# A change to a kernel

A Trainium2 kernel in raw Bass. Each change is traced through the code before it is run; then its result is given, and at the end why.

## The inputs

From the reference program:

~~~python
kernel_name = 'mk_adaln_d1_jaxref_r8_e8f9ed'
~~~

The reference program's inputs, by name, type and shape:

~~~text
L0_attn_x: float32 [8, 256, 128]
L0_attn_W_qkv: float32 [384, 128]
L0_attn_W_o: float32 [128, 128]
L0_ffn_W1: float32 [128, 512]
L0_ffn_b1: float32 [512]
L0_ffn_W2: float32 [512, 128]
L0_ffn_b2: float32 [128]
L0_ffn_ln_gamma: float32 [128]
L0_ffn_ln_beta: float32 [128]
L0_ffn_Wr: float32 [128, 8]
L0_ffn_br: float32 [8]
L0_c: float32 [8, 128]
L0_wmod: float32 [128, 768]
~~~

## The kernel

This version passes the check below. Parts that the changes do not touch are left out, as marked.

~~~python
from contextlib import ExitStack
import math
import numpy as np
import concourse.bass as bass
from concourse import mybir
F32 = mybir.dt.float32
BF16 = mybir.dt.bfloat16
U32 = mybir.dt.uint32
ALU = mybir.AluOpType
ACT = mybir.ActivationFunctionType
AX = mybir.AxisListType
P = 128
B, S, D = 8, 256, 128
NH, HD = 16, 8
NBLK = S // P
FF = 512
NC = FF // P
NE = 8
G = 4
HG = NH // G
NPART = 3
R_PROD = NPART * NPART * HD
R_BIAS = 6
# ... lines 24 to 34 stand in the diff
EPS = 1e-5
ROTS = 4
# ... lines 37 to 46 stand in the diff
W1_STEP, W2_STEP = 31, 35
B1_STEP, B1_USE = 0, 36
FFN_STEP = E_LAG + B * G
FIRST_STEP = B * G + 1
# ... lines 51 to 59 stand in the diff
        def sem(name):
            return ctx.enter_context(nc.semaphore(name))
        x_all = sb("x_all", [P, B, NBLK, D])
# ... lines 63 to 68 stand in the diff
        woTg = sb("woTg", [P, B, D])
        w1_sb = sb("w1_sb", [P, FF])
        w2_sb = sb("w2_sb", [P, NC, D])
        w1p = sb("w1p", [P, FF])
        w2p = sb("w2p", [P, NC, D])
        w1a = sb("w1a", [P, FF])
        w2a = sb("w2a", [P, FF])
# ... lines 76 to 86 left out
        c_in = sb("c_in", [B, D])
# ... lines 88 to 99 left out
        part8 = sb("part8", [P, 2, 6, S], BF16)
        resid = sb("resid", [P, 2, S])
        Qs = sb("Qs", [R_E, ROTS, NH, S], BF16)
        Ks = sb("Ks", [R_E, ROTS, NH, S], BF16)
        Vx = sb("Vx", [P, 4, NBLK, NH, 32])
        nmax = sb("nmax", [P, 2, NBLK, NH])
        nmT = sb("nmT", [NH, 2, R_MAX, S], BF16)
        PT = sb("PT", [P, 2, 3, HG * P])
        U = sb("U", [P, 2, S])
# ... lines 109 to 116 stand in the diff
        cand = sb("cand", [P, 4], U32)
        nxt = sb("nxt", [P, 4], U32)
        probe = sb("probe", [P, NBITS + 1, 4], U32)
        nm1 = sb("nm1", [P, B * NBLK])
        n2 = sb("n2", [P, 4, D])
        h2 = sb("h2", [P, NPAIR, 4, D])
# ... lines 123 to 132 left out
        esum = sb("esum", [P, 4])
        esum1 = sb("esum1", [P, 4])
        pr = sb("pr", [P, 2, 2, 4])
        hid = sb("hid", [P, 2, NC, 4 * P])
        yt = sb("yt", [P, 2, 4, D])
        ob = sb("ob", [P, 2, 4, D])
        b2a = sb("b2a", [P, D])
        b2t = sb("b2t", [P, D])
        b2m = sb("b2m", [P, 2, P], BF16)
        rmask = hid.rearrange("p a c t -> p (a c t)").bitcast(BF16).rearrange("p (m k c t) -> p m k c t", m=2, k=2, c=NC)[:, 1]
        rtmp = sb("rtmp", [P, NC])
        yt_flat = yt.rearrange("p a i d -> p (a i d)")
        wqkv_in = yt_flat[:, 0:3 * D].rearrange("p (j d) -> p j d", j=3)
        wo_in = yt_flat[:, 3 * D:4 * D]
        wmod_sb = ob.rearrange("p a i d -> p (a i d)")[:, 0:6 * D]
        rows = lgT.rearrange("e (r d) -> e r d", r=4)
        rowt = n2[0:B, 0:2, :]
        beta_w = n2[:, 2, :]
        b1a = b1_bc
# ... lines 152 to 164 stand in the diff
                 "b1abs_done", "b1m_done", "b1rank", "b2m_done", "b2rank", "b2p_done", "dve_self", "pool_self", "act_self"]
        q = {n: sem(n) for n in names}
        part_w = [sem(f"part_w{i}") for i in range(2)]
        stack_in = [sem(f"stack_in{i}") for i in range(ROTS)]
        rows_in = [sem(f"rows_in{i}") for i in range(ROW_DMAS)]
        stored = [sem(f"stored{i}") for i in range(2)]
        mrow_in = [sem(f"mrow_in{i}") for i in range(2)]
# ... lines 172 to 174 left out
        ROT = lambda b: b % ROTS
        def batch_at(t, offset):
            k = t - offset
            return k // G if k % G == 0 and 0 <= k // G < B else None
# ... lines 179 to 181 left out
        def sel_bit(t):
            return t if 0 <= t < NBITS else None
        SETS = {}
        count = 0
# ... lines 186 to 191 left out
        def _(sp):
            sp.dma_start(c_in[:, :], c).then_inc(q["c_in"], 16)
            sp.dma_start(x_all[:, 0], x[0].rearrange("(i p) d -> p i d", p=P)).then_inc(x_in[0], 16)
            sp.dma_start(wmod_sb[:, :], wmod).then_inc(q["wmod_in"], 16)
            sp.dma_start(x_all[:, 1], x[1].rearrange("(i p) d -> p i d", p=P)).then_inc(x_in[1], 16)
            sp.dma_start(w1_sb[:, :], w1).then_inc(q["w1_in"], 16)
            sp.dma_start(w2_sb[:, :, :], w2.rearrange("(c p) d -> p c d", p=P)).then_inc(q["w2_in"], 16)
            sp.dma_start(x_all[:, 2], x[2].rearrange("(i p) d -> p i d", p=P)).then_inc(x_in[2], 16)
            sp.dma_start(b1_bc[:, :], b1.partition_broadcast(P)).then_inc(q["bc_in"], 16)
            sp.dma_start(b2_bc[:, :], b2.partition_broadcast(P)).then_inc(q["bc_in"], 16)
            sp.dma_start(vecs[0:NC, :], b1.rearrange("(c p) -> c p", p=P)).then_inc(q["vec_in"], 16)
            for r, vec in enumerate((b2, gamma, beta)):
                sp.dma_start(vecs[NC + r:NC + r + 1, :], vec.rearrange("(a n) -> a n", a=1)).then_inc(q["vec_in"], 16)
# ... lines 205 to 210 stand in the diff
                sp.wait_ge(q["rows_out"], 16)
                for i in range(ROW_DMAS):
                    bs = slice(i * B // ROW_DMAS, (i + 1) * B // ROW_DMAS)
                    sp.dma_start(rows_bc[:, bs].rearrange("p b r d -> p (b r d)"),
                                 rows_dram[bs].rearrange("b r d -> (b r d)").partition_broadcast(P)).then_inc(rows_in[i], 16)
            def stack(b):
                i = b % 2
                sp.wait_ge(q["split_done"], b + 1)
                sp.dma_start(parts_dram[b, 0:6].rearrange("s p t -> p s t"), part8[:, i]).then_inc(part_w[i], 16)
                sp.dma_start(parts_dram[b, 6:8].rearrange("s p t -> p s t"), part8[:, i, 3:5]).then_inc(part_w[i], 16)
# ... lines 221 to 237 stand in the diff
                if b is not None:
                    stack(b)
                    if b == 1:
                        load_rows()
            for p in range(NPAIR - 1):
                sp.wait_ge(q["ob_done"], p + 1)
                sp.dma_start(out[2 * p:2 * p + 2].rearrange("b (i t) d -> t (b i) d", t=P), ob[:, p % 2]).then_inc(stored[p % 2], 16)
            for k in range(2):
                sp.wait_ge(q["ob_done"], NPAIR + k)
                sp.dma_start(out[B - 2 + k].rearrange("(i t) d -> t i d", t=P),
                             ob[:, (NPAIR - 1) % 2, NBLK * k:NBLK * (k + 1)]).then_inc(stored[(NPAIR - 1) % 2], 16)
            sp.wait_ge(stored[0], 16 * 2)
            sp.wait_ge(stored[1], 16 * 3)
# ... lines 251 to 256 stand in the diff
            gp.memset(beta_w[:, :], 1.0).then_inc(q["pool_set"], 1)
            for col, k in enumerate((K_STAT - 1, P * FF - K_STAT,
                                     2 * (P * FF - K_STAT) - P * FF, 2 * (K_STAT - 1) - P * FF)):
                gp.memset(ktab[:, col:col + 1], float(k)).then_inc(q["pool_set"], 1)
            def rstd(n0, n1_, k):
                gp.wait_ge(q["ln_stat"], k)
                gp.tensor_scalar(ve1[:, n0:n1_], mv1[:, n0:n1_, 1], EPS, None, op0=ALU.add).then_inc(q["pool_self"], 1)
                gp.tensor_scalar(nm1[:, n0:n1_], mv1[:, n0:n1_, 0], -1.0, None, op0=ALU.mult).then_inc(q["neg_mean"], 1)
                gp.wait_ge(q["pool_self"], k)
                gp.tensor_tensor(rs1[:, n0:n1_], ve1[:, n0:n1_], mhalf[:, n0:n1_], op=ALU.pow).then_inc(q["ln_rstd"], 1)
            def normal(b):
                gp.wait_ge(q["neg_mean"], b + 1)
                gp.wait_ge(q["ln_rstd"], b + 1)
                if b >= 2:
                    gp.wait_ge(q["t_done"], b - 1)
                for i in range(NBLK):
                    k = 2 * b + i
                    last = gp.tensor_scalar(n1[:, b % 2, i, :], x_all[:, b, i, :], nm1[:, k:k + 1], rs1[:, k:k + 1],
                                            op0=ALU.add, op1=ALU.mult)
                last.then_inc(q["n1_done"], 1)
            def lower_parts(b):
                i = b % 2
                gp.wait_ge(q["res_done"], b + 1)
                if b >= 2:
                    gp.wait_ge(part_w[i], 32 * (b // 2))
                gp.tensor_copy(part8[:, i, 1:5:3, :], resid[:, :, :]).then_inc(q["mid_done"], 1)
                gp.wait_ge(q["mid_done"], b + 1)
                gp.tensor_tensor(part8[:, i, 2:6:3, :], resid[:, :, :], part8[:, i, 1:5:3, :], op=ALU.subtract).then_inc(q["split_done"], 1)
            def gate(b):
                if b == 0:
                    gp.wait_ge(q["pe_set"], 6)
                gp.wait_ge(rows_in[b * ROW_DMAS // B], 16)
                gp.tensor_tensor(woTg[:, b, :], woT[:, :], rows_bc[:, b, 0, :], op=ALU.mult).then_inc(q["wog_done"], 1)
            own = [B]
            def deviation(ready, p, ve, mv, rs, done):
                ks = slice(4 * p, 4 * p + 4)
                own[0] += 1
                gp.wait_ge(q[ready], p + 1)
                gp.tensor_scalar(ve[:, ks], mv[:, ks, 1], EPS, None, op0=ALU.add).then_inc(q["pool_self"], 1)
                gp.wait_ge(q["pool_self"], own[0])
                gp.tensor_tensor(rs[:, ks], ve[:, ks], mhalf[:, ks], op=ALU.pow).then_inc(q[done], 1)
# ... lines 298 to 301 left out
            def c_exp(p):
                gp.wait_ge(q["logit_done"], p + 1)
                gp.tensor_tensor(ex[:, :, :], eul[:, :, :], lg[:, :, :], op=ALU.pow).then_inc(q["ex_done"], 1)
# ... lines 305 to 316 stand in the diff
                    gp.tensor_scalar(rmask[:, k % 2, k // 2], b1a[:, :], colsa[:, k // 2:k // 2 + 1], None,
                                     op0=(ALU.is_gt, ALU.is_lt)[k % 2]).then_inc(q["b1m_done"], 1)
            for t in range(T_FIRST, T_END):
                b, g, e = lagged(t, E_LAG)
                if b is not None:
                    for j in range(3):
                        gp.wait_ge(q["exp_done"], 3 * e + j + 1)
                        if j == 0:
                            v = PT[:, e % 2, 0].rearrange("p (h q) -> p h q", h=HG)
                        else:
# ... lines 327 to 338 stand in the diff
                if 0 <= t - WO_STEP < B:
                    gate(t - WO_STEP)
                if 0 <= t - B1_STEP < NC:
# ... lines 342 to 353 left out
        def _(act):
            act.dma_start(ident[:, :], ident_c).then_inc(q["ident_in"], 16)
            act.dma_start(wqkv_in[:, :, :], w_qkv.rearrange("(j p) d -> p j d", p=P)).then_inc(q["qkvw_in"], 16)
            act.dma_start(wo_in[:, :], w_o).then_inc(q["qkvw_in"], 16)
            act.wait_ge(q["pe_set"], 1)
            act.activation(c_e[:, :], psQ[:, 0:B], ACT.Exp, scale=-1.0).then_inc(q["act_set"], 1)
            for b in range(3, B):
                act.dma_start(x_all[:, b], x[b].rearrange("(i p) d -> p i d", p=P)).then_inc(x_in[b], 16)
            act.wait_ge(q["w1_in"], 16)
            act.activation(w1a[:, :], w1_sb[:, :], ACT.Abs).then_inc(q["act_set"], 1)
            act.wait_ge(q["w2_in"], 16)
            act.activation(w2a[:, :], w2_sb.rearrange("p c d -> p (c d)"), ACT.Abs).then_inc(q["act_set"], 1)
            def exp_unit(t, j):
                b, g, e = lagged(t, E_LAG)
                if b is None:
                    return
                u = 3 * e + j
                act.wait_ge(q["e_done"], u + 1)
# ... lines 372 to 384 stand in the diff
                    act.wait_ge(q["f1_done"], 4 * 2 * (p - 1))
                    act.wait_ge(q["lgT_done"], p - 1)
                act.activation(h2T[:, p % 2], (psE[1] if p else psX)[:, :], ACT.Copy).then_inc(q["h2T_done"], 1)
            def c_act_l(p):
# ... lines 389 to 391 left out
                act.activation(lgT[:, :], (psE[1] if p else psX)[0:NE, :], ACT.Copy).then_inc(q["lgT_out"], 1)
            def gelus(n):
                p, w = n // 2, n % 2
                for ch in range(NC):
                    act.wait_ge(q["f1_done"], 4 * n + ch + 1)
                    if n >= 2 and ch == 0:
                        act.wait_ge(q["f2_done"], n - 1)
                    if n == 1 and ch == 0:
                        act.wait_ge(q["b1p_done"], 1)
                    bias = b1p[:, ch:ch + 1] if w else cols[:, ch:ch + 1]
# ... lines 402 to 407 stand in the diff
                    if b:
# ... lines 409 to 421 stand in the diff
                    act.wait_ge(q["t_done"], b + 1)
                    if b >= 2:
# ... lines 424 to 426 left out
                    act.activation(h1T[:, b % 2], psQ[:, 0:S], ACT.Identity, scale=modT[:, 1, b:b + 1],
                                   bias=modT[:, 0, b:b + 1]).then_inc(q["h1_done"], 1)
                b = batch_at(t, AT_QK)
                if b is not None:
# ... lines 431 to 433 left out
                    act.activation(part8[:, b % 2, 0:4:3, :], psQ.rearrange("p (a t) -> p a t", a=2),
                                   ACT.Copy).then_inc(q["hi_done"], 1)
                b = batch_at(t, AT_V)
                if b is not None:
                    act.wait_ge(q["v_done"], b + 1)
                    if b == 0:
                        act.wait_ge(q["pool_set"], POOL_SETS)
                    if b >= 4:
                        act.wait_ge(q["pv_done"], G * (b - 3))
# ... lines 443 to 456 stand in the diff
                    c_act_l(0)
                if t == FFN_STEP:
# ... lines 459 to 465 left out
        def _(pe):
            mm = nc.tensor.matmul
            tr = nc.tensor.transpose
            pe.wait_ge(q["c_in"], 16)
            pe.wait_ge(q["ident_in"], 16)
            tr(psQ[:, 0:B], c_in[:, :], ident[0:B, 0:B]).then_inc(q["pe_set"], 1)
            pe.wait_ge(q["qkvw_in"], 32)
            for j in range(3):
                tr(psS[0][:, j * P:(j + 1) * P], wqkv_in[:, j, :], ident[:, :])
            tr(psS[0][:, 3 * P:4 * P], wo_in[:, :], ident[:, :]).then_inc(q["pe_set"], 1)
            pe.wait_ge(q["dve_set"], SETS["silu"])
            pe.wait_ge(q["wmod_in"], 16)
# ... lines 478 to 480 left out
            mm(psE[1][0:B, 0:512], c_s[:, :], wmod_sb[:, 2 * D:6 * D], start=True, stop=True).then_inc(q["pe_set"], 1)
            def vectors():
                pe.wait_ge(q["vec_in"], 16 * 6)
                tr(psS[1][:, 0:NC + 3], vecs[:, :], ident[0:NC + 3, 0:NC + 3]).then_inc(q["pe_set"], 1)
            def router_sums():
                pe.wait_ge(q["pool_set"], POOL_SETS)
                pe.wait_ge(q["dve_set"], SETS["beta"])
                mm(psO[:, 0:NE], beta_w[:, :], wrg[:, :], start=True, stop=True)
                mm(psO[:, NE:2 * NE], woTg[:, 0, :], wr_sb[:, :], start=True, stop=True).then_inc(q["pe_set"], 1)
            def s_unit(t, j):
                b, g, m = lagged(t, 0)
                if b is None:
# ... lines 493 to 499 stand in the diff
                if u >= 2:
                    pe.wait_ge(q["max_done"], u - 1)
                if j == 0:
                    mm(bank[:, :], mask5[:, HG, :], mask5[:, 0:HG, :].rearrange("p h k -> p (h k)"), start=True, stop=False, skip_group_check=True)
                    for i in range(HG):
                        h = HG * g + i
                        last = mm(bank[:, i * P:(i + 1) * P], Qs[0:R_S, r, h, 0:P], Ks[0:R_S, r, h, 0:P],
                                  start=False, stop=True, skip_group_check=True)
                else:
                    mm(bank.rearrange("p (h k) -> p h k", h=2)[:, :, P:S], mask5[:, HG, :], mask5[:, 0:2, :],
                       start=True, stop=False, skip_group_check=True)
                    for i in range(2):
                        h = HG * g + 2 * (j - 1) + i
                        last = mm(bank[:, i * S:(i + 1) * S], Qs[0:R_S, r, h, P:S], Ks[0:R_S, r, h, :],
                                  start=False, stop=True, skip_group_check=True)
                last.then_inc(q["s_done"], 1)
            def e_unit(t, j):
                b, g, e = lagged(t, E_LAG)
                if b is None:
                    return
                u, r, bank = 3 * e + j, ROT(b), psE[(3 * e + j) % 2]
                if g == 0 and j == 0:
                    pe.wait_ge(mrow_in[b % 2], 32 * (b // 2 + 1))
                if u >= 2:
                    pe.wait_ge(q["exp_done"], u - 1)
                if j == 0:
                    for i in range(HG):
                        h = HG * g + i
                        last = mm(bank[:, i * P:(i + 1) * P], Ks[0:R_E, r, h, P:S], Qs[0:R_E, r, h, P:S],
                                  start=True, stop=True, skip_group_check=True)
                else:
                    for i in range(2):
                        h = HG * g + 2 * (j - 1) + i
                        last = mm(bank[:, i * S:(i + 1) * S], Ks[0:R_E, r, h, 0:P], Qs[0:R_E, r, h, :],
                                  start=True, stop=True, skip_group_check=True)
                last.then_inc(q["e_done"], 1)
            def pv(t):
                b, g, e = lagged(t, E_LAG + 1)
                if b is None:
                    return
                pe.wait_ge(q["sel_done"], 3 * e + 3)
                if g == 0:
                    pe.wait_ge(q["v_out"], b + 1)
                if e:
# ... lines 544 to 550 stand in the diff
                    h = HG * g + i
                    mm(psO[32 * i:32 * i + 32, 0:S], Vx[:, b % 4, 0, h, :],
                       PT[:, e % 2, 1 + i // 2, (i % 2) * S:(i % 2 + 1) * S], start=True, stop=False,
                       skip_group_check=True)
                for i in range(HG):
                    h = HG * g + i
                    last = mm(psO[32 * i:32 * i + 32, P:S], Vx[:, b % 4, 1, h, :], pt0[:, i, :],
                              start=False, stop=True, skip_group_check=True)
                last.then_inc(q["pv_done"], 1)
            def ut(t):
                b, g, e = lagged(t, E_LAG + 1)
                if b is None:
                    return
                pe.wait_ge(q["u_done"], e + 1)
                if e:
                    pe.wait_ge(q["a_done"], e)
                b = batch_at(t, AT_OT)
                if b is not None:
                    pe.wait_ge(q["at_out"], b + 1)
                b = batch_at(t, AT_Y)
                if b is not None:
                    pe.wait_ge(q["x2_done"], b + 1)
                for i in range(NBLK):
                    last = tr(psU[:, i * P:(i + 1) * P], U[:, e % 2, i * P:(i + 1) * P], ident[:, :])
                last.then_inc(q["ut_done"], 1)
            free_x = [None]
            def claim_x(reader):
                if free_x[0]:
                    pe.wait_ge(*free_x[0])
                free_x[0] = reader
# ... lines 581 to 600 left out
            def f1(n, chunks=range(NC)):
# ... lines 602 to 607 left out
                for ch in chunks:
                    k = NC * n + ch
                    if k < 2:
                        pe.wait_ge(q["max_done"], 3 * G * B)
                    elif k == 2:
                        pe.wait_ge(q["v_out"], B)
                    elif k == 3:
                        pe.wait_ge(q["exp_done"], 3 * G * B)
                    else:
                        pe.wait_ge(q["gelu_done"], k - NF + 1)
                    mm(psF[k % NF][:, :], wt[:, ch * P:(ch + 1) * P], h2T[:, p % 2], start=True, stop=True).then_inc(q["f1_done"], 1)
            def f2(n):
# ... lines 620 to 627 left out
                for i in range(4):
                    if n == 2 * NPAIR - 1 and i == 2:
                        last.then_inc(q["f2_done"], 1)
                        claim_x(None)
                        bank = psX
                    for ch in range(NC):
# ... lines 634 to 657 stand in the diff
                b = batch_at(t, AT_OT)
                if b is not None:
                    pe.wait_ge(q["a_done"], G * (b + 1))
                    for i in range(NBLK):
# ... lines 662 to 669 stand in the diff
                    pe.wait_ge(q["at_out"], b + 1)
                    pe.wait_ge(q["a_done"], min(t - E_LAG - 1, B * G))
# ... lines 672 to 691 stand in the diff
                    if b == 0:
                        pe.wait_ge(q["dve_set"], SETS["silu"])
                    else:
                        pe.wait_ge(q["v_out"], b)
                    for i in range(NBLK):
                        last = tr(psQ[:, i * P:(i + 1) * P], n1[:, b % 2, i, :], ident[:, :])
# ... lines 698 to 705 left out
                if b is not None:
                    pe.wait_ge(q["res_done"], b + 1)
# ... lines 708 to 712 left out
                if t == VEC_STEP + 1:
# ... lines 714 to 716 left out
                    mm(psX[:, 0:2 * P], ones_b[:, :], b2m.rearrange("p a d -> p (a d)"), start=True, stop=True).then_inc(q["b2rank"], 1)
                if t == B1_USE:
                    pe.wait_ge(q["b1m_done"], 2 * NC)
# ... lines 720 to 750 left out
        def _(v):
# ... lines 752 to 804 left out
            def router_constants():
                v.wait_ge(q["pe_set"], 6)
                ds(ve.tensor_copy(gsum[:, 0:NE], psO[:, 0:NE]))
                ds(ve.tensor_tensor(gsum[:, NE:2 * NE], psO[:, NE:2 * NE], br_bc[:, :], op=ALU.add))
                v.wait_ge(q["pool_set"], POOL_SETS)
            def first_cand():
                v.wait_ge(q["act_set"], 3)
# ... lines 812 to 824 stand in the diff
            def next_cand(n):
                bit = NBITS - 1 - n
                v.wait_ge(q["cond_done"], n + 1)
                v.wait_ge(q["nxt_done"], n + 1)
                ve.scalar_tensor_tensor((cand if bit else cur)[:, :], cond[:, :], bit, nxt[:, :], op0=ALU.logical_shift_left,
                                        op1=ALU.bitwise_or).then_inc(q["cand_done"], 1)
            def after_next(n):
                ve.tensor_tensor(nxt[:, :], cand[:, :], probe[:, n + 2, :], op=ALU.bitwise_xor).then_inc(q["nxt_done"], 1)
            def maxima(t, j):
                b, g, m = lagged(t, 0)
                if b is None:
                    return
                if g == 0 and j == 0 and b >= 2:
                    v.wait_ge(q["nmT_done"], b - 1)
                v.wait_ge(q["s_done"], 3 * m + j + 1)
                bank = psS[(3 * m + j) % 2]
                if j == 0:
                    ve.tensor_reduce(nmax[:, b % 2, 0, HG * g:HG * (g + 1)], bank.rearrange("p (h k) -> p h k", h=HG),
                                     axis=AX.X, op=ALU.max, negate=True).then_inc(q["max_done"], 1)
                else:
                    h = HG * g + 2 * (j - 1)
                    ve.tensor_reduce(nmax[:, b % 2, 1, h:h + 2], bank.rearrange("p (h k) -> p h k", h=2),
                                     axis=AX.X, op=ALU.max, negate=True).then_inc(q["max_done"], 1)
# ... lines 848 to 912 left out
            def combine(n):
# ... lines 914 to 920 left out
                for k, (bank, blocks) in enumerate(pieces):
# ... lines 922 to 928 left out
                    if w:
# ... lines 930 to 937 left out
                        ve.tensor_tensor(ob[:, p % 2, bs], yt[:, 1, bs], xp[:, bs], op=ALU.add).then_inc(q["ob_done"], 1)
            def find_tiers(a, top, bot):
                t0, t1 = msk[:, 0], msk[:, 1]
                v.wait_ge(q["cand_done"], NBITS + 1)
# ... lines 942 to 944 left out
            def perturb(w, dst):
                then_self(ve.scalar_tensor_tensor(dst, w, 0.8, msk[:, 1], op0=ALU.mult, op1=ALU.mult))
                ve.tensor_tensor(dst, dst, w, op=ALU.add).then_inc(q["pert_done"], 1)
            def tiers(low, high, w, dst, tmp, k, done):
# ... lines 949 to 952 left out
                ve.tensor_tensor(dst, dst, w, op=ALU.add).then_inc(q[done], 1)
            def bias_sizes():
                v.wait_ge(q["bc_in"], 32)
# ... lines 956 to 960 left out
            def b2_masks():
                then_self(absolute(b2a[:, :], b2_bc[:, :]))
                for k, op in enumerate((ALU.is_gt, ALU.is_lt)):
                    last = ve.tensor_scalar(b2m[:, k], b2a[:, :], colsa[:, NC:NC + 1], None, op0=op)
                last.then_inc(q["b2m_done"], 1)
            def perturb_b2():
                v.wait_ge(q["b2rank"], 1)
# ... lines 968 to 981 stand in the diff
                    ve.tensor_tensor(x_all[:, b], x_all[:, b], psU[:, 0:S].rearrange("p (i d) -> p i d", i=NBLK),
                                     op=ALU.add).then_inc(q["x2_done"], 1)
                b = batch_at(t, AT_SPLIT)
                if b is not None:
                    i = b % 2
                    v.wait_ge(q["hi_done"], b + 1)
                    if b:
# ... lines 989 to 1005 stand in the diff
                    pu = psU[:, 0:S].rearrange("p (i h r) -> p i h r", i=NBLK, h=HG)
# ... lines 1007 to 1018 stand in the diff
                    make_rows()
                if t == VEC_STEP:
# ... lines 1021 to 1054 left out
def bf16_bits(a):
    return (np.ascontiguousarray(a, np.float32).view(np.uint32) >> 16).astype(np.uint16)
def probes():
    bits = [1 << (NBITS - 1 - n) for n in range(NBITS)]
    p = np.array([[b, b, b - 1, b - 1] for b in bits], np.uint32)
    flips = [p[n + 1] ^ p[n + 2] for n in range(NBITS - 2)] + [p[NBITS - 1]]
    return np.concatenate([p[0:2], np.array(flips, np.uint32)]).reshape(-1)
def constants():
    rest = slopes()
    sp = []
    for _ in range(3):
        part = (rest.view(np.uint32) & 0xFFFF0000).view(np.float32)
        sp.append(part)
        rest = rest - part
    pos = np.arange(S, dtype=np.float32)
    kc = np.ones((R_BIAS + R_MAX, NH, S), np.float32)
    qc = np.zeros((R_BIAS, NH, S), np.float32)
    for i in range(3):
        kc[i] = sp[i][:, None]
# ... lines 1074 to 1083 stand in the diff
def kernel(**inputs):
    import concourse.bacc as bacc
    from concourse.bass_utils import run_bass_kernel_spmd
    nc = bacc.Bacc("TRN2", target_bir_lowering=False, num_devices=1)
    arrays = {f"in_{short}": np.ascontiguousarray(inputs[name]) for name, short in _INS}
# ... lines 1089 to 1097 left out
~~~

## The check

Each version is built for the chip and then run in the instruction-level simulator with its race detector on. The run must end, and the outputs must be finite and agree with the reference within bounds. A version can fail by a data race, a semaphore race, a deadlock, NaN or inf, wrong values, a read of memory that it has not written, or a refusal by the build. The simulator fills memory that was never written with NaN and refuses most reads of bytes that still belong to an earlier tile.

## Change 1, to the kernel above

~~~diff
--- before.py
+++ after.py
@@ -24,11 +24,11 @@
 R_MAX = 2
 R_S = R_PROD + R_BIAS
 R_E = R_S + R_MAX
-E_LAG = 5
-T_FIRST = -10
-AT_N1, AT_T, AT_QK, AT_SPLIT, AT_V = -10, -9, -8, -7, -6
-AT_NMT = G - 1
-AT_NMLO = G
+E_LAG = 6
+T_FIRST = -9
+AT_N1, AT_T, AT_QK, AT_SPLIT, AT_V = -9, -7, -6, -5, -4
+AT_NMT = G
+OWN_SPLIT = 2
 AT_OT, AT_Y = E_LAG + G + 1, E_LAG + G + 2
 NBITS = 31
 NEG = -1.0e30
@@ -37,10 +37,10 @@
 K_STAT = int(P * FF * 0.1 / 2)
 K_B1 = int(FF * 0.1 / 2)
 K_B2 = int(D * 0.1 / 2)
-ROWS_STEP, VEC_STEP, WO_STEP = -8, -3, 5
+ROWS_STEP, VEC_STEP, WO_STEP = -7, -3, 5
 ROW_DMAS = 4
 T_END = AT_Y + G * (B - 1) + 1
-LN1_AT = {-9: 1, -6: 2, 0: 3, 1: 4, 2: 5, 3: 6, 4: 7}
+LN1_AT = {-9: 1, -4: 2, 0: 3, 1: 4, 2: 5, 3: 6, 4: 7}
 LN_STAT_AT = {30: 0, 33: 1, 36: 2}
 LN_USE_AT = {32: 0, 34: 1, 37: 2}
 LN_NEXT_AT = {33: 0, 35: 1, 38: 2}
@@ -51,9 +51,9 @@
 NF = 4
 assert T_END - FFN_STEP - 1 == NC // 2 and NBITS <= W1_STEP and AT_Y + G * 5 < B1_USE
 NPAIR = B // 2
-POOL_SETS = 12
+POOL_SETS = 14
 def adaln_block(nc, x, w_qkv, w_o, w1, b1, w2, b2, gamma, beta, wr, br, c, wmod,
-                k_const, q_const, ident_c, mask_c, probe_c, parts_dram, rows_dram, out):
+                k_const, q_const, ident_c, probe_c, parts_dram, rows_dram, out):
     with ExitStack() as ctx:
         def sb(name, shape, dt=F32):
             return ctx.enter_context(nc.sbuf_tensor(name, shape, dt))
@@ -63,6 +63,7 @@
         ident = sb("ident", [P, P])
         mask5 = sb("mask5", [P, HG + 1, P], BF16)
         ones_b = sb("ones_b", [P, P], BF16)
+        ones_f = sb("ones_f", [P, P])
         wqkT = sb("wqkT", [P, 2, D])
         wvT = sb("wvT", [P, D])
         woT = sb("woT", [P, D])
@@ -109,8 +110,8 @@
         rden = sb("rden", [P, NBLK, HG])
         A = sb("A", [P, 2, NBLK, D])
         AT = sb("AT", [P, S])
-        msk = sb("msk", [P, 4, FF], BF16)
-        cnt = sb("cnt", [P, 4, NC], BF16)
+        msk = sb("msk", [P, 3, FF], BF16)
+        acc = sb("acc", [P, 4])
         ktab = sb("ktab", [P, 4])
         cond = sb("cond", [P, 4], U32)
         cur = sb("cur", [P, 4], U32)
@@ -152,13 +153,13 @@
         banks = [ctx.enter_context(nc.psum_tensor(f"bank{i}", [P, 512], F32)) for i in range(8)]
         psS, psE, psO, psU, psQ, psX = banks[0:2], banks[2:4], banks[4], banks[5], banks[6], banks[7]
         x_in = [sem(f"x_in{b}") for b in range(B)]
-        names = ["qkvw_in", "c_in", "ident_in", "wmod_in", "vec_in", "w1_in", "w2_in", "const_in", "bc_in", "probe_in",
+        names = ["qkvw_in", "c_in", "ident_in", "wmod_in", "vec_in", "w1_in", "w2_in", "const_in", "bc_in", "probe_in", "mask_set",
                  "pool_set", "dve_set", "act_set", "pe_set",
                  "ln_stat", "ln_rstd", "neg_mean", "n1_done", "t_done", "h1_done", "qk_done", "v_done", "v_out",
                  "hi_done", "res_done", "mid_done", "split_done", "s_done", "max_done", "nmT_done", "nmhi_done",
                  "nmlo_done", "e_done", "exp_done", "sel_done", "pv_done", "u_done", "ut_done",
                  "rd_done", "a_done", "at_done", "at_out", "y_done", "x2_done", "rows_out",
-                 "wog_done", "cand_done", "m_dve", "m_act", "cnt_done", "cnt_out",
+                 "wog_done", "cand_done", "m_dve", "m_act",
                  "tot_done", "cond_done", "nxt_done", "ln2_stat", "ln2_rstd", "h2_done", "ln3_stat", "ln3_rstd",
                  "h2T_psum", "h2T_done", "lgT_done", "lgT_out", "lg_psum", "lg_read", "logit_done", "ex_done",
                  "f1_done", "f2_done", "gelu_done", "y_read", "ob_done", "pert_done", "b1p_done",
@@ -205,6 +206,10 @@
             sp.dma_start(probe.rearrange("p n c -> p (n c)"), probe_c.partition_broadcast(P)).then_inc(q["probe_in"], 16)
             sp.dma_start(wr_sb[:, :], wr).then_inc(q["vec_in"], 16)
             sp.dma_start(br_bc[:, :], br.partition_broadcast(P)).then_inc(q["vec_in"], 16)
+            def rot(a):
+                return a.rearrange("r (h t) -> r h t", h=NH).unsqueeze(1).broadcast_to([a.shape[0], ROTS, NH, S])
+            sp.dma_start(Qs[R_PROD:R_S], rot(q_const)).then_inc(q["const_in"], 16)
+            sp.dma_start(Ks[R_PROD:R_E], rot(k_const)).then_inc(q["const_in"], 16)
             def load_rows():
                 sp.wait_ge(q["dve_set"], SETS["rows"])
                 sp.dma_start(rows_dram, rows[:, :, :]).then_inc(q["rows_out"], 16)
@@ -221,17 +226,17 @@
                 if b >= ROTS:
                     sp.wait_ge(q["e_done"], 3 * G * (b - ROTS + 1))
                 sp.wait_ge(part_w[i], 32 * (b // 2 + 1))
-                for stack_t, first in ((Qs, 0), (Ks, NPART)):
-                    src = parts_dram[b, first:first + NPART].rearrange("s (d h) t -> (s d) (h t)", d=HD)
-                    rep = bass.AP(tensor=src.tensor, offset=src.offset,
-                                  ap=[list(src.ap[0]), [0 if first == 0 else P * S, NPART], [1, NH * S]])
-                    sp.dma_start(stack_t[0:R_PROD, ROT(b)].rearrange("r h t -> r (h t)"), rep).then_inc(stack_in[ROT(b)], 16)
+                for stack_t, first, turn in ((Qs, 0, 0), (Ks, NPART, P * S)):
+                    part = parts_dram[b, first:first + NPART].rearrange("s (d h) t -> (s d) (h t)", d=HD)
+                    three = bass.AP(tensor=part.tensor, offset=part.offset,
+                                    ap=[list(part.ap[0]), [turn, NPART], [1, NH * S]])
+                    sp.dma_start(stack_t[0:R_PROD, ROT(b)].rearrange("r h t -> r (h t)"), three).then_inc(stack_in[ROT(b)], 16)
             def mrows(b):
                 sp.wait_ge(q["nmlo_done"], b + 1)
                 sp.dma_start(Qs[R_S:R_S + 1, ROT(b)], nmT[:, b % 2, 0, :]).then_inc(mrow_in[b % 2], 16)
                 sp.dma_start(Qs[R_S + 1:R_E, ROT(b)], nmT[:, b % 2, 1, :]).then_inc(mrow_in[b % 2], 16)
             for t in range(T_FIRST, T_END):
-                b = batch_at(t, AT_NMLO)
+                b = batch_at(t, AT_NMT)
                 if b is not None:
                     mrows(b)
                 b = batch_at(t, AT_SPLIT)
@@ -251,6 +256,8 @@
         @block.gpsimd
         def _(gp):
             gp.memset(ones_b[:, :], 1.0).then_inc(q["pool_set"], 1)
+            gp.memset(ones_f[:, :], 1.0).then_inc(q["pool_set"], 1)
+            gp.memset(mask5[:, 0:HG, :], 0.0).then_inc(q["pool_set"], 1)
             gp.memset(mhalf[:, :], -0.5).then_inc(q["pool_set"], 1)
             for i in range(4):
                 gp.memset(Vx[:, i], 1.0).then_inc(q["pool_set"], 1)
@@ -305,12 +312,10 @@
             gp.memset(eul[:, :, :], math.e).then_inc(q["pool_set"], 1)
             gp.wait_ge(q["pool_set"], POOL_SETS)
             rstd(0, NBLK, 1)
-            def rot(a):
-                return a.rearrange("r (h t) -> r h t", h=NH).unsqueeze(1).broadcast_to([a.shape[0], ROTS, NH, S])
-            normal(0)
-            gp.dma_start(Qs[R_PROD:R_S], rot(q_const)).then_inc(q["const_in"], 16)
-            gp.dma_start(Ks[R_PROD:R_E], rot(k_const)).then_inc(q["const_in"], 16)
-            gp.dma_start(mask5[:, :, :], mask_c.rearrange("p (h k) -> p h k", h=HG + 1)).then_inc(q["const_in"], 16)
+            gp.wait_ge(q["ident_in"], 16)
+            gp.tensor_copy(mask5[:, HG, :], ident[:, :]).then_inc(q["mask_set"], 1)
+            gp.affine_select(out=mask5[:, 0:HG, :], in_=mask5[:, 0:HG, :], compare_op=ALU.is_ge, fill=NEG, base=0,
+                             pattern=[[0, HG], [-1, P]], channel_multiplier=1).then_inc(q["mask_set"], 1)
             def bias_masks(i):
                 gp.wait_ge(q["b1abs_done"], 1)
                 for k in (2 * i, 2 * i + 1):
@@ -327,12 +332,12 @@
                             v = PT[:, e % 2, j].rearrange("p (h q) -> p h q", h=2)[:, :, 0:P]
                         gp.affine_select(out=v, in_=v, compare_op=ALU.is_ge, fill=0.0, base=0,
                                          pattern=[[0, v.shape[1]], [1, P]], channel_multiplier=-1).then_inc(q["sel_done"], 1)
-                b = batch_at(t, AT_SPLIT)
-                if b is not None:
-                    lower_parts(b)
                 b = batch_at(t, AT_N1)
                 if b:
                     normal(b)
+                b = batch_at(t, AT_SPLIT)
+                if b is not None and b >= OWN_SPLIT:
+                    lower_parts(b)
                 if t in LN1_AT:
                     b = LN1_AT[t]
                     rstd(NBLK * b, NBLK * (b + 1), b + 1)
@@ -372,13 +377,13 @@
                 if e >= 2 and j == 0:
                     act.wait_ge(q["pv_done"], e - 1)
                 act.activation(PT[:, e % 2, j], psE[u % 2][:, :], ACT.Exp).then_inc(q["exp_done"], 1)
-            def sign_masks(n):
+            def sign_counts(n):
                 act.wait_ge(q["cand_done"], n + 1)
                 if n:
-                    act.wait_ge(q["cnt_done"], n)
+                    act.wait_ge(q["tot_done"], n)
                 for col, w in ((2, w1a), (3, w2a)):
-                    act.activation(msk[:, col], w[:, :], ACT.Sign, bias=cand[:, col:col + 1].bitcast(F32),
-                                   scale=-(1.0 - 2.0 ** -24)).then_inc(q["m_act"], 1)
+                    act.activation(msk[:, 2], w[:, :], ACT.Sign, bias=cand[:, col:col + 1].bitcast(F32),
+                                   scale=-(1.0 - 2.0 ** -24), accum_out=acc[:, col:col + 1]).then_inc(q["m_act"], 1)
             def c_act_h(p):
                 act.wait_ge(q["h2T_psum"], p + 1)
                 if p >= 2:
@@ -402,6 +407,8 @@
                     act.activation(hid[:, n % 2, ch, :], psF[(4 * n + ch) % NF][:, :], ACT.Gelu_apprx_tanh,
                                    bias=bias).then_inc(q["gelu_done"], 1)
             for t in range(T_FIRST, T_END):
+                if sel_bit(t) is not None:
+                    sign_counts(t)
                 b = batch_at(t, AT_OT)
                 if b is not None:
                     act.wait_ge(q["at_done"], b + 1)
@@ -409,13 +416,19 @@
                         act.wait_ge(q["y_done"], b)
                     act.activation(AT[:, :], psU[:, 0:S], ACT.Copy).then_inc(q["at_out"], 1)
                 exp_unit(t, 0)
-                exp_unit(t, 1)
                 b, g, e = lagged(t, E_LAG + 1)
                 if b is not None:
                     act.wait_ge(q["pv_done"], e + 1)
                     if e >= 2:
                         act.wait_ge(q["ut_done"], e - 1)
                     act.activation(U[:, e % 2], psO[:, 0:S], ACT.Copy).then_inc(q["u_done"], 1)
+                b = batch_at(t, AT_NMT)
+                if b is not None:
+                    act.wait_ge(q["nmT_done"], b + 1)
+                    if b >= 2:
+                        act.wait_ge(mrow_in[b % 2], 32 * (b // 2))
+                    act.activation(nmT[:, b % 2, 0, :], psO[0:NH, 0:S], ACT.Copy).then_inc(q["nmhi_done"], 1)
+                exp_unit(t, 1)
                 exp_unit(t, 2)
                 b = batch_at(t, AT_T)
                 if b is not None:
@@ -443,14 +456,6 @@
                     act.activation(Vx[:, b % 4, :, :, 0:HD],
                                    psQ[:, 0:S].rearrange("p (i h d) -> p i h d", i=NBLK, h=NH),
                                    ACT.Copy).then_inc(q["v_out"], 1)
-                b = batch_at(t, AT_NMT)
-                if b is not None:
-                    act.wait_ge(q["nmT_done"], b + 1)
-                    if b >= 2:
-                        act.wait_ge(mrow_in[b % 2], 32 * (b // 2))
-                    act.activation(nmT[:, b % 2, 0, :], psO[0:NH, 0:S], ACT.Copy).then_inc(q["nmhi_done"], 1)
-                if sel_bit(t + 1) is not None:
-                    sign_masks(t + 1)
                 if t == FIRST_STEP:
                     c_act_h(0)
                 if t == FIRST_STEP + 1:
@@ -493,7 +498,8 @@
                     return
                 u, r, bank = 3 * m + j, ROT(b), psS[(3 * m + j) % 2]
                 if m == 0 and j == 0:
-                    pe.wait_ge(q["const_in"], 16 * 3)
+                    pe.wait_ge(q["const_in"], 16 * 2)
+                    pe.wait_ge(q["mask_set"], 2)
                     pe.wait_ge(q["dve_set"], SETS["cols"])
                 if g == 0 and j == 0:
                     pe.wait_ge(stack_in[r], 32 * (b // ROTS + 1))
@@ -544,7 +550,7 @@
                     pe.wait_ge(q["u_done"], e)
                 else:
                     pe.wait_ge(q["dve_set"], SETS["all"])
-                if t % G == 0:
+                if t % G == 1:
                     pe.wait_ge(q["nmlo_done"], min(t // G, B))
                 pt0 = PT[:, e % 2, 0].rearrange("p (h q) -> p h q", h=HG)
                 for i in range(HG):
@@ -634,24 +640,13 @@
                         last = mm(bank[:, i * P:(i + 1) * P], hid[:, n % 2, ch, i * P:(i + 1) * P], wt[:, ch, :],
                                   start=(ch == 0), stop=(ch == NC - 1), skip_group_check=True)
                 last.then_inc(q["f2_done"], 1)
-            def count(n):
-                if n is None:
-                    return
-                claim_x((q["cnt_out"], n + 1))
-                pe.wait_ge(q["m_dve"], n + 1)
-                pe.wait_ge(q["m_act"], 2 * n + 2)
-                for col in range(4):
-                    for ch in range(NC):
-                        last = mm(psX[:, col * NC + ch:col * NC + ch + 1], msk[:, col, ch * P:(ch + 1) * P],
-                                  ones_b[:, 0:1], start=True, stop=True, skip_group_check=True)
-                last.then_inc(q["cnt_done"], 1)
             def total(n):
                 if n is None:
                     return
                 claim_x((q["cond_done"], n + 1))
-                for ch in range(NC):
-                    last = mm(psX[:, 0:4], ones_b[:, :], cnt[:, :, ch], start=(ch == 0), stop=(ch == NC - 1))
-                last.then_inc(q["tot_done"], 1)
+                pe.wait_ge(q["m_dve"], n + 1)
+                pe.wait_ge(q["m_act"], 2 * n + 2)
+                mm(psX[:, 0:4], ones_f[:, :], acc[:, :], start=True, stop=True).then_inc(q["tot_done"], 1)
             for t in range(T_FIRST, T_END):
                 n = sel_bit(t)
                 s_unit(t, 0)
@@ -662,8 +657,8 @@
                         last = tr(psU[:, i * P:(i + 1) * P], A[:, b % 2, i, :], ident[:, :])
                     last.then_inc(q["at_done"], 1)
                 e_unit(t, 0)
-                s_unit(t, 1)
                 e_unit(t, 1)
+                pv(t)
                 b = batch_at(t, AT_Y)
                 if b is not None:
                     pe.wait_ge(q["wog_done"], b + 1)
@@ -672,20 +667,21 @@
                     for i in range(NBLK):
                         last = mm(psU[:, i * P:(i + 1) * P], AT[:, i * P:(i + 1) * P], woTg[:, b, :], start=True, stop=True)
                     last.then_inc(q["y_done"], 1)
-                count(n)
-                pv(t)
-                s_unit(t, 2)
+                s_unit(t, 1)
+                e_unit(t, 2)
                 total(n)
-                e_unit(t, 2)
-                ut(t)
                 b = batch_at(t, AT_NMT)
                 if b is not None:
                     pe.wait_ge(q["max_done"], 3 * G * (b + 1))
                     if b == 0:
                         pe.wait_ge(q["dve_set"], SETS["all"])
+                    if t > E_LAG:
+                        pe.wait_ge(q["u_done"], min(t - E_LAG, B * G))
                     for i in range(NBLK):
                         last = tr(psO[0:NH, i * P:(i + 1) * P], nmax[:, b % 2, i, :], ident[:, :])
                     last.then_inc(q["nmT_done"], 1)
+                ut(t)
+                s_unit(t, 2)
                 b = batch_at(t, AT_T)
                 if b is not None:
                     pe.wait_ge(q["n1_done"], b + 1)
@@ -812,13 +808,12 @@
                 v.wait_ge(q["probe_in"], 16)
                 ve.tensor_copy(cand[:, :], probe[:, 0, :]).then_inc(q["cand_done"], 1)
                 ve.tensor_copy(nxt[:, :], probe[:, 1, :]).then_inc(q["nxt_done"], 1)
-            def dve_masks(n):
+            def dve_counts(n):
                 v.wait_ge(q["cand_done"], n + 1)
-                ve.tensor_scalar(msk[:, 0], w1a[:, :], cand[:, 0:1].bitcast(F32), None, op0=ALU.is_lt)
-                ve.tensor_scalar(msk[:, 1], w2a[:, :], cand[:, 1:2].bitcast(F32), None, op0=ALU.is_lt).then_inc(q["m_dve"], 1)
-            def counted(n):
-                v.wait_ge(q["cnt_done"], n + 1)
-                ve.tensor_copy(cnt.rearrange("p a c -> p (a c)"), psX[:, 0:4 * NC]).then_inc(q["cnt_out"], 1)
+                for col, w in ((0, w1a), (1, w2a)):
+                    last = ve.tensor_scalar(msk[:, col], w[:, :], cand[:, col:col + 1].bitcast(F32), 0.0, op0=ALU.is_lt,
+                                            op1=ALU.add, accum_out=acc[:, col:col + 1])
+                last.then_inc(q["m_dve"], 1)
             def decide(n):
                 v.wait_ge(q["tot_done"], n + 1)
                 ve.tensor_tensor(cond[:, :], psX[:, 0:4], ktab[:, :], op=ALU.is_le).then_inc(q["cond_done"], 1)
@@ -968,14 +963,7 @@
                 tiers(psX[:, 0:P], psX[:, P:2 * P], b2_bc[:, :], b2p_bc[:, :], b2t[:, :], K_B2, "b2p_done")
             for t in range(T_FIRST, T_END):
                 n = sel_bit(t)
-                b = batch_at(t, AT_NMLO)
-                if b is not None:
-                    v.wait_ge(q["nmhi_done"], b + 1)
-                    ve.tensor_tensor(nmT[:, b % 2, 1, :], psO[0:NH, 0:S], nmT[:, b % 2, 0, :], op=ALU.subtract).then_inc(q["nmlo_done"], 1)
                 maxima(t, 0)
-                maxima(t, 1)
-                if n is not None:
-                    counted(n)
                 b = batch_at(t, AT_Y)
                 if b is not None:
                     v.wait_ge(q["y_done"], b + 1)
@@ -989,17 +977,32 @@
                         v.wait_ge(q["split_done"], b)
                     pq = psQ.rearrange("p (a t) -> p a t", a=2)
                     ve.tensor_tensor(resid[:, :, :], pq, part8[:, i, 0:4:3, :], op=ALU.subtract).then_inc(q["res_done"], 1)
-                maxima(t, 2)
+                    if b < OWN_SPLIT:
+                        v.wait_ge(q["res_done"], b + 1)
+                        ve.tensor_copy(part8[:, i, 1:5:3, :], resid[:, :, :]).then_inc(q["mid_done"], 1)
+                        v.wait_ge(q["mid_done"], b + 1)
+                        ve.tensor_tensor(part8[:, i, 2:6:3, :], resid[:, :, :], part8[:, i, 1:5:3, :],
+                                         op=ALU.subtract).then_inc(q["split_done"], 1)
+                maxima(t, 1)
+                b = batch_at(t, AT_NMT)
+                if b is not None:
+                    v.wait_ge(q["nmhi_done"], b + 1)
+                    ve.tensor_tensor(nmT[:, b % 2, 1, :], psO[0:NH, 0:S], nmT[:, b % 2, 0, :], op=ALU.subtract).then_inc(q["nmlo_done"], 1)
                 if n is not None:
                     decide(n)
+                    next_cand(n)
+                if t == -1:
+                    first_cand()
+                if sel_bit(t + 1) is not None:
+                    dve_counts(t + 1)
+                    if n is not None:
+                        after_next(n)
+                maxima(t, 2)
                 b, g, e = lagged(t, E_LAG + 1)
                 if b is not None:
                     v.wait_ge(q["ut_done"], e + 1)
                     ve.reciprocal(rden[:, :, :], psU[:, 0:S].rearrange("p (i h r) -> p i h r", i=NBLK, h=HG)[:, :, :, HD]
                                   ).then_inc(q["rd_done"], 1)
-                if n is not None:
-                    next_cand(n)
-                if b is not None:
                     v.wait_ge(q["rd_done"], e + 1)
                     if g == 0 and b >= 2:
                         v.wait_ge(q["at_done"], b - 1)
@@ -1007,12 +1010,6 @@
                     ve.tensor_tensor(A[:, b % 2, :, HG * HD * g:HG * HD * (g + 1)].rearrange("p i (h d) -> p i h d", h=HG),
                                      pu[:, :, :, 0:HD], rden[:, :, :].unsqueeze(3).broadcast_to([P, NBLK, HG, HD]),
                                      op=ALU.mult).then_inc(q["a_done"], 1)
-                if t == -1:
-                    first_cand()
-                if sel_bit(t + 1) is not None:
-                    dve_masks(t + 1)
-                    if n is not None:
-                        after_next(n)
                 if t in LN1_AT:
                     ln1(LN1_AT[t])
                 if t == ROWS_STEP:
@@ -1074,10 +1071,8 @@
         qc[i] = pos[None, :]
         kc[3 + i] = pos[None, :]
         qc[3 + i] = -sp[i][:, None]
-    above = np.where(np.arange(P)[None, :] > np.arange(P)[:, None], NEG, 0.0)
-    mask = np.concatenate([above] * HG + [np.eye(P)], axis=1)
     return {"k_const": bf16_bits(kc.reshape(-1, NH * S)), "q_const": bf16_bits(qc.reshape(-1, NH * S)),
-            "ident_c": np.eye(P, dtype=np.float32), "mask_c": bf16_bits(mask), "probe_c": probes()}
+            "ident_c": np.eye(P, dtype=np.float32), "probe_c": probes()}
 _INS = [("L0_attn_x", "x"), ("L0_attn_W_qkv", "w_qkv"), ("L0_attn_W_o", "w_o"), ("L0_ffn_W1", "w1"), ("L0_ffn_b1", "b1"),
         ("L0_ffn_W2", "w2"), ("L0_ffn_b2", "b2"), ("L0_ffn_ln_gamma", "gamma"), ("L0_ffn_ln_beta", "beta"),
         ("L0_ffn_Wr", "wr"), ("L0_ffn_br", "br"), ("L0_c", "c"), ("L0_wmod", "wmod")]
~~~

### Trace

1. The hunks, in order.
   - Schedule constants: E_LAG 6, T_FIRST -9, AT_N1/T/QK/SPLIT/V = -9/-7/-6/-5/-4, AT_NMT = 4. AT_NMLO is removed and OWN_SPLIT = 2 added. ROWS_STEP and LN1_AT move.
   - POOL_SETS goes from 12 to 14, and the `mask_c` argument is dropped.
   - `ones_f` is added. `msk` goes from 4 to 3 columns, and `cnt` is replaced by fp32 `acc`.
   - Semaphore names: `mask_set` is added, `cnt_done` and `cnt_out` are removed.
   - Sync queue: the Qs/Ks constant loads move here, names change in `stack`, and `mrows` moves to AT_NMT.
   - Pool: two memsets are added. `mask5` is now built on chip. `normal(0)` and the three DMAs leave the preamble. `lower_parts` follows `normal` and runs only for b >= 2.
   - ACT: `sign_counts` uses `accum_out`. The U copy and the NMT copy move forward.
   - PE: `const_in` and `mask_set` waits, the pv wait at `t % G == 1`, `count` removed, `total` reads `acc`, units reordered.
   - DVE: `dve_counts`, reordering, and its own split for b < 2.
   - Host: `mask_c` is removed.

2. Pool sets. The new increments are `ones_f` and the `mask5` zero memset, so 12 + 2 = 14, which matches POOL_SETS. The mask is then built after `gp.wait_ge(q["pool_set"], POOL_SETS)`, so the in-place `affine_select` follows the memset's completion. The identity copy waits `ident_in` 16. PE waits `mask_set` 2. For query partition p and key k, the select keeps p - k >= 0 and fills NEG elsewhere, as the host mask did.

3. Constant loads. `const_in` now gets two DMAs, and PE waits 32. The rows R_PROD onwards are disjoint from the rows `stack` writes. `mrows` rewrites Qs rows 78 and 79, while the constant for Qs covers R_PROD:R_S only. These agree.

4. Counting. Does PE read `acc` too early, or does a later count overwrite it under PE? `total(n)` waits `m_dve` n+1 and `m_act` 2n+2. The next `sign_counts` waits `tot_done` n+1. The next `dve_counts` waits `cand_done`, which follows `cond_done`, which follows `tot_done`. So each `acc` column is stable while the matmul reads it. The totals against `ktab` are unchanged: the lt-counts and sign sums are integers of at most 512 per partition. The two ACT Sign passes both write `msk[:, 2]`, which no printed line reads; the ScalarE queue is strict FIFO by the Trainium skill's TensorE material. Only the `acc` results matter.

5. psO. Does pv overwrite the max rows before DVE subtracts them? NMT of batch b is at t = 4b+4. pv at t = 4b+5 has t % 4 == 1 and waits `nmlo_done` min(b+1, 8). For b = 0 pv does not exist until t = 7, where no such wait is made. There `sel_done` 3 follows the step-6 `e_unit`, which waits `mrow_in[0]` 32, and that DMA waits `nmlo_done` 1, so the order is held. In the other direction, NMT at t = 8 waits `u_done` 2, which the step-8 U copy gives; ACT does that copy before its own NMT copy. No cycle here.

6. Units in one step. `e_unit(t, 2)` needs `exp_done` 3e+1, which ACT produces before U. ACT's U needs `pv_done`, which PE issues before `s_unit(t, 1)`. DVE `decide` needs `total`, issued before `ut`. The order is consistent.

7. Who now normalises batch 0? The diff removes `normal(0)` from the Pool preamble. The loop line that remains is `b = batch_at(t, AT_N1)` followed by `if b:` and `normal(b)`. At t = -9, `k = t - offset = 0` and batch_at returns 0. Zero is false, so `normal(0)` is not called. At t = -5 it is called with 1, at -1 with 2, at 3 with 3, and so on up to t = 19 with 7. That is seven calls. `normal` is the printed place that writes `n1` and increments `n1_done`. No added DVE or ACT line writes `n1`. The hunk offsets (+7 before this hunk, +5 after it, +5 at the next) leave no hidden insertion. The declaration of `n1` lies in left-out lines.

8. What PE does then. At t = -7 it runs T for batch 0: `pe.wait_ge(q["n1_done"], b + 1)`, that is 1. Pool goes on: `rstd` for batch 1 at t = -9 needs DVE's `ln1(1)` at t = -9, then `normal(1)` at t = -5 needs `neg_mean` 2 and `ln_rstd` 2, both available. No `lower_parts` stands in between, since b < 2 is skipped. So `n1_done` reaches 1 from batch 1's data in `n1[:, 1]`. PE passes the wait and executes `tr(psQ[...], n1[:, b % 2, i, :], ident)` with b = 0, reading `n1[:, 0]`. Its first writer would be `normal(2)`, which waits `gp.wait_ge(q["t_done"], b - 1)` = 1, that is, until this very transpose is done. So on every schedule PE reads bytes that nothing has written.

9. Does anything stop the run before that read? The PE instructions ahead of it are the setup transposes and modulation matmuls, whose producers are unchanged in the printed lines. No `s_unit` or `e_unit` exists at t < 0.

10. What follows if the run continued. The NaN would go through psQ into `h1T[:, 0]`, then part8 and Vx. Later, T(2) at PE t = 1 waits `n1_done` 3, which needs `normal(3)` at Pool t = 3. Pool at t = 2 first runs `rstd` for batch 5 (`LN1_AT` 2: 5), waiting for `ln1(5)` at the end of DVE step 2. DVE step 2 needs `s_unit(2, 0)`, which PE cannot issue while it stands at T(2) in step 1. That is a cycle. Even without it, T(7) wants 8 while the count ends at 7. So a deadlock lies behind the first fault, later in time.

11. Remaining places. DVE's own split for b = 0, 1 waits `res_done` and `mid_done` between its dependent operations, and no part8 reuse wait is needed for b < 2. `lower_parts` waits `mid_done` b+1, with counts 1 and 2 already made by DVE in order. `mrow_in` reuse waits 32*(b//2), matching two DMAs per batch of that parity. These hold.

12. Weighing. The dropped `normal(0)` is certain. Its first effect is PE's transpose of the never-written `n1[:, 0]` at step -7. The NaN that follows and the deadlock around steps 1 and 2 come after. The simulator may report the NaN value or the hang instead, but the read of unwritten memory is met first. The forecast is a failure by reading memory that was never written.

Verdict before the run: it reads memory that it has not written, or goes out of bounds (chance of passing: 3 in 100).

### Result

The version produced NaN or inf.

~~~text
NonfiniteError: bank6 has 32768 nan elements, 100%
~~~

## Trying a fix

Step 8 found this fault. `bank6` is `psQ`, and 32768 is 128 x 256, the elements of `psQ[:, 0:S]` that the transposes of unwritten `n1[:, 0]` fill. Batch 0 must be normalised; the loop already stands at its step, so its truth test needs mending.

~~~diff
--- before.py
+++ after.py
@@ -334,5 +334,5 @@
                                          pattern=[[0, v.shape[1]], [1, P]], channel_multiplier=-1).then_inc(q["sel_done"], 1)
                 b = batch_at(t, AT_N1)
-                if b:
+                if b is not None:
                     normal(b)
                 b = batch_at(t, AT_SPLIT)
~~~

At t = -9 Pool now calls `normal(0)` after the preamble's `rstd(0, NBLK, 1)`, so `n1[:, 0]` is written before the transpose at t = -7. `n1_done` counts batches again: T(2) at t = 1 needs 3, given by `normal(2)` at t = -1, which removes the later cycle too. The remaining risk is a fault in the reordered units or the `accum_out` counts that the early NaN hid. The printed waits agree, so a pass is likely. Chance of passing: 90 in 100.

The patched version failed with a data race.

~~~text
RaceCondition: Single-core race (core 0)
WRITE(msk) without proper synchronization with prior op WRITE(msk) which is Activation instruction #17, but this WRITE is only synchronized with Activation instructions through #16.
Prior Instruction I-585 : ACT Activation wait:S[cand_done]>=1 out=[dt.bfloat16@msk_set+1024:[[1536, 128], [1, 512]], dt.float32@acc_set+2:[[4, 128], [1, 1]]] in=[dt.float32@w1a_set:[[512, 128], [1, 512]], dt.float32@cand_set+2:[[4, 128], [1, 1]], -0.9999999403953552, 0] func=ActivationFunctionType.Sign  update:S[m_act]++1
Current Instruction I-586 : ACT Activation out=[dt.bfloat16@msk_set+1024:[[1536, 128], [1, 512]], dt.float32@acc_set+3:[[4, 128], [1, 1]]] in=[dt.float32@w2a_set:[[512, 128], [1, 512]], dt.float32@cand_set+3:[[4, 128], [1, 1]], -0.9999999403953552, 0] func=ActivationFunctionType.Sign  update:S[m_act]++1
~~~

### A second try, on top of the first

The first try's fault is gone: no NaN is reported, and a race that it hid now shows. I-585 and I-586 are the two `Sign` passes of `sign_counts(0)`. Both write `msk[:, 2]`: with rows of 1536 elements, `msk_set+1024` is column 2, width 512. Their `acc` columns, 2 and 3, differ. I-585 is Activation instruction #17, and I-586 carries no wait, so it is ordered only through #16. Queue order alone does not count as completion, which step 4 of the trace took it to do. The change set this off by replacing `msk[:, col]` with `msk[:, 2]`. The second pass has to wait for the first, which `m_act` at 2n + 1 signals. Restoring a fourth column would also serve, but would give back the 1024 bytes per partition that the change saves. The first pass of the next count is already ordered through `tot_done`, and `dve_counts` writes two separate columns.

~~~diff
--- before.py
+++ after.py
@@ -383,4 +383,6 @@
                     act.wait_ge(q["tot_done"], n)
                 for col, w in ((2, w1a), (3, w2a)):
+                    if col == 3:
+                        act.wait_ge(q["m_act"], 2 * n + 1)
                     act.activation(msk[:, 2], w[:, :], ACT.Sign, bias=cand[:, col:col + 1].bitcast(F32),
                                    scale=-(1.0 - 2.0 ** -24), accum_out=acc[:, col:col + 1]).then_inc(q["m_act"], 1)
~~~

At count n, `m_act` stands at 2n before the first pass and reaches 2n + 1 when it completes, so the added wait orders the two writes and cannot deadlock. The second pass's increment comes after that wait, and PE still waits for 2n + 2. No space is added. What remains is a later fault that the race hid, in the accumulated counts or the reordered units; the printed waits show none, so a pass is likely. Chance of passing: 86 in 100.

The patched version passed the check.

The run confirms both patches together: no NaN, no race, outputs within bounds. The patched version was not run on a chip. The loop guard cures the missing batch and keeps the change's shorter preamble. The wait on `m_act` orders the two writes to the shared column; it gives up any overlap of the two Sign passes. A fourth `msk` column is the other place to mend, at the cost of space. The wait was not tested alone. The first try's remark that the printed waits agree was false: no wait stood between the two Sign passes.

## Why change 1 failed

The rule that decides the first fault comes from the code: a semaphore count says how many calls finished, not which slot was written. Before the change, the preamble's `normal(0)` covered batch 0, so the loop's `if b:` was right to skip it and `n1_done` 1 meant that slot 0 was filled.

The second fault has its own rule, which the race message bears out: two instructions in one engine's queue are issued in order, but off TensorE the check counts a write as finished only where a wait or an explicit drain has seen its completion. Before the change each Sign pass wrote its own column, `msk[:, col]`, so the two passes needed no order between them.

A chip would be harmed by the first fault: batch 0 would be transposed from whatever SBUF held, and the shifted count would later stall T(2). That chip behaviour was not run. The second fault touches mask values that no printed line reads, so as far as the printed lines show, the added wait meets the check's rule and changes no value that is used.

The trace in hindsight. The forecast of a failure and of its source was right, though the kind it named, a read of unwritten memory, was reported as NaN or inf. Steps 7 and 8 decided it, and they hold: `normal(0)` is never called, and `n1_done` 1 is raised by `normal(1)`. Step 12 allowed for the NaN report.

Step 4 saw both Sign passes write `msk[:, 2]` and let it go on strict FIFO order, since only the `acc` results matter. The run of the first try shows that the check refuses this. Its finding that `acc` is stable while PE reads it agrees with the patched version's pass.

The deadlock of step 10 follows from the code but was not run; the patched version makes eight calls and lacks it. Step 9 rested partly on left-out setup lines.

To carry over. When a preamble call for the first batch is removed in a reschedule, check that the loop's guard (`if b:` against `is not None`) now runs that batch, and that a counting semaphore cannot be satisfied by a later batch's increment into another slot. When scratch columns are merged, check that a wait (or, within one engine, an explicit drain) separates the writes that now share one, off TensorE even on one engine, and even if nothing reads them.
